# A change to a kernel

A Trainium2 kernel in raw Bass. Each change is traced through the code before it is run; then its result is given, and at the end why.

## The inputs

From the reference program:

~~~python
kernel_name = 'mk_seq_postln_d1_jaxref_r8_e3c83c'
~~~

The reference program's inputs, by name, type and shape:

~~~text
L0_attn_hidden_states: float32 [8, 512, 256]
L0_attn_W_qkvz: float32 [256, 12288]
L0_attn_W_ba: float32 [256, 64]
L0_attn_conv_weight: float32 [8192, 4]
L0_attn_A_log: float32 [32]
L0_attn_dt_bias: float32 [32]
L0_attn_norm_weight: float32 [128]
L0_attn_W_out: float32 [4096, 256]
L0_ffn_W_up: float32 [1024, 256]
L0_ffn_W_gate: float32 [1024, 256]
L0_ffn_W_down: float32 [256, 1024]
~~~

## The kernel

This version passes the check below. Parts that the changes do not touch are left out, as marked.

~~~python
import numpy as np
import concourse.bass as bass
from concourse import mybir
from contextlib import ExitStack
B, S, H = 8, 512, 256
NK, R, D = 16, 2, 128
NV = NK * R
KT = H // 128
C = 128
NC = S // C
NB = B * NC
NU = NC * R
TAPS = 4
WCOL = 2 * D + 2 * R * D
ITS = NK * B
LEVELS = 6
E = 1024
ET = E // 128
ESC = 256.0
KINDS = 3
SMALL = NC * KINDS * R
EPS, LN_EPS, TERN_EPS = 1e-6, 1e-5, 1e-8
f32, f16, bf16, u16 = mybir.dt.float32, mybir.dt.float16, mybir.dt.bfloat16, mybir.dt.uint16
ALU, ACT, AX = mybir.AluOpType, mybir.ActivationFunctionType, mybir.AxisListType
ds = bass.ds
class Signal:
    def __init__(self, nc, ctx, name, per=1):
        self.sem, self.per = ctx.enter_context(nc.semaphore(name)), per
    def wait(self, engine, it, n):
        if isinstance(it, int) and it < 0:
            return
        engine.wait_ge(self.sem, it * self.per + n)
def build(nc, io):
    with ExitStack() as ctx:
        def sb(name, shape, dt=f32):
            return ctx.enter_context(nc.sbuf_tensor(name, shape, dt))
# ... lines 37 to 40 left out
        with ExitStack() as attention:
            def sa(name, shape, dt=f32):
                return attention.enter_context(nc.sbuf_tensor(name, shape, dt))
# ... lines 44 to 50 left out
def gates(nc, io, m):
    yacc, ident, wout, vec, cw, rows_dram = (m[k] for k in ("yacc", "ident", "wout", "vec", "cw", "rows_dram"))
    with ExitStack() as ctx:
        def sb(name, shape, dt=f32):
            return ctx.enter_context(nc.sbuf_tensor(name, shape, dt))
        def signal(name, per=1):
            return Signal(nc, ctx, name, per)
# ... lines 58 to 86 left out
        turn_mm, turn_out, rows_out, chain = signal("g_turn_mm"), signal("g_turn_out"), signal("g_rows_out", 16), signal("g_chain")
# ... lines 88 to 119 left out
        def _(pe):
            pe.wait_ge(consts_in.sem, LOADED)
            def project(b):
# ... lines 123 to 149 left out
        def _(act):
# ... lines 151 to 155 left out
            nc.scalar.activation(e[:, :, :, :], e[:, :, :, :], ACT.Exp, scale=-1.0).then_inc(exp_abs.sem, 1)
# ... lines 157 to 164 left out
            for g in range(NTURN):
                w, n0 = g % 2, g // 2 * 4
                act.wait_ge(turn_mm.sem, g + 1)
                nc.scalar.activation(rows[:, w, n0 * C:(n0 + 4) * C], pt[g % 2][0:3 * NV, 0:4 * C],
                                     ACT.Copy).then_inc(turn_out.sem, 1)
        @block.vector
        def _(ve):
            links = [0]
            def link(ins):
                links[0] += 1
                ins.then_inc(chain.sem, 1)
                ve.wait_ge(chain.sem, links[0])
# ... lines 177 to 190 left out
            nc.vector.tensor_tensor(aa, aa, dtb[:, None, :].broadcast_to([128, NB, NV]), ALU.add).then_inc(x_ready.sem, 1)
# ... lines 192 to 207 left out
            nc.vector.scalar_tensor_tensor(out=graw[:, :, :], in0=sp_[:, :, 1, :], scalar=-1.0,
                                           in1=na[:, None, :].broadcast_to([128, NB, NV]),
                                           op0=ALU.mult, op1=ALU.mult).then_inc(graw_ready.sem, 1)
# ... lines 211 to 216 left out
            link(nc.vector.scalar_tensor_tensor(out=hj[:, :, :], in0=sp_[:, :, 0, :], scalar=-1.0, in1=gs[:, :, :],
                                                op0=ALU.mult, op1=ALU.subtract))
            nc.vector.tensor_tensor(dl[:, :, :], hj[:, :, :], gl[:, :, :], ALU.add).then_inc(dl_ready.sem, 1)
            for w, src in enumerate((hj, gs)):
                link(nc.vector.tensor_copy(parts[:, :, w, 0, :], src[:, :, :]))
                link(nc.vector.tensor_tensor(r1[:, :, :], src[:, :, :], parts[:, :, w, 0, :], ALU.subtract))
                link(nc.vector.tensor_copy(parts[:, :, w, 1, :], r1[:, :, :]))
                link(nc.vector.tensor_tensor(r1[:, :, :], r1[:, :, :], parts[:, :, w, 1, :], ALU.subtract))
# ... lines 225 to 227 left out
def delta_rule(nc, io, m):
    yacc, ident, wout, vec, cw, rows_dram = (m[k] for k in ("yacc", "ident", "wout", "vec", "cw", "rows_dram"))
    with ExitStack() as ctx:
        def sb(name, shape, dt=f32):
            return ctx.enter_context(nc.sbuf_tensor(name, shape, dt))
        def signal(name, per=1):
            return Signal(nc, ctx, name, per)
        ident16 = sb("ident16", [128, 128], f16)
# ... lines 236 to 238 left out
        masks = sb("masks", [128, LEVELS, 128], u16)
        mask2 = sb("mask2", [128, 128], f16)
# ... lines 241 to 243 left out
        small = [sb(f"small{p}", [128, NC, KINDS, R]) for p in range(2)]
# ... lines 245 to 247 left out
        conv = [sb(f"conv{c}", [128, S]) for c in range(4)]
        junk = sb("junk", [128, 4 * NC, C], bf16)
        ssq = sb("ssq", [128, 2, NC])
        ssqe = sb("ssqe", [128, 2, NC])
        rn = sb("rn", [128, 2, NC])
        tokn = [sb(f"tokn{c}", [128, NC, D]) for c in range(2)]
        kq = [sb(f"kq{p}", [128, NC, 2, C]) for p in range(2)]
        vt = [sb(f"vt{p}", [128, NC, R, D]) for p in range(2)]
        zs = [sb(f"zs{p}", [128, NC, R, D]) for p in range(2)]
        kw = [sb(f"kw{p}", [128, NC, R, D]) for p in range(2)]
        et = sb("et", [128, NU, C])
        a32 = sb("a32", [128, NU, C])
# ... lines 260 to 266 stand in the diff
        attn = [sb(f"attn{p}", [128, NU, C]) for p in range(2)]
        st = sb("st", [128, R, D])
        res = sb("res", [128, R, D])
        yb = sb("yb", [128, R, D])
        qe = sb("qe", [128, R, D])
        xo = sb("xo", [128, NC, R, D])
        rs = sb("rs", [128, NU])
        rse = sb("rse", [128, NU])
        rr = sb("rr", [128, NU])
        xt = sb("xt", [128, NU, C])
        pa = [ctx.enter_context(nc.psum_tensor(f"pa{i}", [128, 512], f32)) for i in range(4)]
        pb = [ctx.enter_context(nc.psum_tensor(f"pb{i}", [128, 512], f32)) for i in range(4)]
# ... lines 279 to 282 left out
        def four(bank):
            return bank[:, :].rearrange("p (n c) -> p n c", n=4)
        def group(t, g):
            return t[:, 4 * g:4 * g + 4, :]
        def per_head(x):
            return x[:, :, None, :].broadcast_to([128, 2, R, C])
        consts_in, made, preset = signal("consts_in", 16), signal("made"), signal("preset")
        w_in, x_in, small_ready = signal("w_in", 16), signal("x_in", 16), signal("small_ready")
        rows_in = [signal(f"rows_in{p}", 32) for p in range(2)]
        proj_mm, tap_first, tapped, silued, z_ready = signal("proj_mm", 6), signal("tap_first", 4), signal("tapped", 12), signal("silued", 4), signal("z_ready", 2)
        turn_mm, squares, eps_in, rnorm, normed = signal("turn_mm", 4), signal("squares", 2), signal("eps_in", 2), signal("rnorm", 2), signal("normed", 2)
        back_mm, kq_ready, vt_ready, kw_ready = signal("back_mm", 2), signal("kq_ready", 2), signal("vt_ready", 2), signal("kw_ready", 2)
        gram_mm, decay_mm, decay_ready, attn_ready, sys_ready, sys_diag, sys_neg = (
            signal(n, 2) for n in ("gram_mm", "decay_mm", "decay_ready", "attn_ready", "sys_ready", "sys_diag", "sys_neg"))
# ... lines 297 to 303 stand in the diff
        gated, o_squares, o_eps, o_rnorm, o_normed, o_turn_mm, xt_ready, out_mm, added = (
            signal(n, 2) for n in ("gated", "o_squares", "o_eps", "o_rnorm", "o_normed", "o_turn_mm", "xt_ready", "out_mm", "added"))
        passed = [signal(f"passed{i}") for i in range(2)]
        block = ctx.enter_context(nc.Block())
        NCONST = 4
        MADE = 6
        @block.sync
        def _(sp):
# ... lines 312 to 315 left out
            def load(a, p):
# ... lines 317 to 320 left out
                decay_mm.wait(sp, a - 2, 2)
# ... lines 322 to 331 left out
        def late(*names):
            return [("late", *name) for name in names]
        def early(*names):
            return [("early", *name) for name in names]
        def back(*names):
            return [("back", *name) for name in names]
        g0, g1 = 0, 1
        K, Q, V0, V1 = range(4)
        def level(l, *between):
# ... lines 341 to 364 stand in the diff
            def step(s, p, streams=("late", "early", "back")):
                at = {"late": (s, p), "early": (s + 1, 1 - p), "back": (s - 1, 1 - p)}
                for stream, stage, n in ORDER:
                    if stream in streams and stage in parts:
                        parts[stage](*at[stream], n)
            step(-1, 1, ("early",))
            step(0, 0, ("late", "early"))
            step(1, 1)
            with engine.Fori(1, ITS // 2 - 1) as j:
                step(2 * j, 0)
                step(2 * j + 1, 1)
            step(LAST - 1, 0)
            step(LAST, 1, ("late", "back"))
            step(LAST + 1, 0, ("back",))
        proj_bank = (pb[0], pb[1], pb[2], pa[0], pa[2], pa[1])
        turn_bank = (pb[0], pb[1], pa[3], pb[2])
# ... lines 381 to 383 left out
        def _(pe):
            made.wait(pe, 0, MADE)
            def project(a, p, c):
                if c == K:
# ... lines 388 to 390 left out
                if c == Q:
                    o_ready.wait(pe, a - 2, NC)
                if c == V0:
                    st_ready.wait(pe, a - 2, NC - 1)
                if c == V1:
                    resid_ready.wait(pe, a - 1, 1)
                for k in range(KT):
                    last = nc.tensor.matmul(proj_bank[c][:, :], wb[:, k, c * D:(c + 1) * D], xb[:, k, :],
                                            start=(k == 0), stop=(k == KT - 1))
                last.then_inc(proj_mm.sem, 1)
            def project_z(a, p, g):
                (resid_ready if g == 0 else inv_ready).wait(pe, a - 1, 2 if g == 0 else 1)
                for n in range(2):
                    for k in range(KT):
                        last = nc.tensor.matmul(proj_bank[4 + g][:, n * R * D:(n + 1) * R * D],
                                                xb[:, k, (2 * g + n) * C:(2 * g + n + 1) * C],
                                                wb[:, k, 4 * D:4 * D + R * D], start=(k == 0), stop=(k == KT - 1))
                last.then_inc(proj_mm.sem, 1)
            def turn(a, p, c):
                silued.wait(pe, a, c + 1)
                if c == V0:
                    inv_ready.wait(pe, a - 1, 2)
# ... lines 413 to 415 left out
            def back_turn(a, p, c):
                normed.wait(pe, a, c + 1)
# ... lines 418 to 420 left out
            def gram(a, p, g):
                kq_ready.wait(pe, a, 2)
                if g == 0:
                    tapped.wait(pe, a, convolved(V1))
                else:
                    z_ready.wait(pe, a, 2)
                for n in range(2):
                    nn = 2 * g + n
                    last = nc.tensor.matmul(pa[g][:, n * 2 * C:(n + 1) * 2 * C], kq[p][:, nn, 0, :],
                                            kq[p][:, nn, :, :], start=True, stop=True)
                last.then_inc(gram_mm.sem, 1)
            def decay_product(a, p, g):
                if g == 0:
                    rows_in[p].wait(pe, a // 2, 32)
                    added.wait(pe, a - 3, 2)
                else:
                    decay_ready.wait(pe, a, 1)
                nc.tensor.matmul(pb[3][:, :], identb[:, :], neg[:, :, :].rearrange("p u c -> p (u c)"),
                                 start=True, stop=True)
                for n in range(2):
                    for h in range(R):
                        u = n * R + h
                        last = nc.tensor.matmul(pb[3][:, u * C:(u + 1) * C], lrow[p][:, h, 2 * g + n, :],
                                                rrow[p][:, h, 2 * g + n, :], start=False, stop=True,
                                                skip_group_check=True)
                last.then_inc(decay_mm.sem, 1)
            def t_first(a, p, g):
                u_first.wait(pe, a, g + 1)
                if g == 0:
                    attn_ready.wait(pe, a, 1)
                else:
                    z_ready.wait(pe, a, 1)
                for u in range(4):
                    last = nc.tensor.transpose(pa[2 * g][:, :].bitcast(f16)[:, u * C:(u + 1) * C],
                                               u16_[:, 4 * g + u, :], ident16[:, :])
                last.then_inc(t_first_mm.sem, 1)
            def p_product(a, p, l):
                for g in range(2):
                    t_ready[g].wait(pe, a, l + 1)
                    if l == 0 and g == 0:
                        attn_ready.wait(pe, a, 2)
                    if l == 0 and g == 1:
                        vt_ready.wait(pe, a, 1)
                    for u in range(4):
                        last = nc.tensor.matmul(pa[2 * g + 1][:, u * C:(u + 1) * C], an16[:, 4 * g + u, :],
                                                t16_[:, 4 * g + u, :], start=True, stop=True)
                    last.then_inc(p_mm.sem, 1)
            def ut_product(a, p, i):
                l, g = i // 2, i % 2
                p_ready.wait(pe, a, i + 1)
                if l:
                    u_ready[g].wait(pe, a, l)
                for u in range(4):
                    last = nc.tensor.matmul(pa[2 * g + 1][:, u * C:(u + 1) * C], u16_[:, 4 * g + u, :],
                                            pl[l][:, 4 * g + u, :], start=True, stop=True)
                last.then_inc(t_mm.sem, 1)
                for u in range(4):
                    last = nc.tensor.matmul(pa[2 * g][:, u * C:(u + 1) * C], pl[l][:, 4 * g + u, :], u16_[:, 4 * g + u, :],
                                            start=True, stop=True)
                last.then_inc(u_mm.sem, 1)
# ... lines 481 to 489 stand in the diff
                for u in range(4):
                    last = nc.tensor.matmul(pa[2 * g + 1][:, u * C:(u + 1) * C], e16[:, 4 * g + u, :],
                                            u16_[:, 4 * g + u, :], start=True, stop=True)
                last.then_inc(fix_mm.sem, 1)
            def keys_state(b, p, n):
                st_ready.wait(pe, b, n)
                y_ready.wait(pe, b, n)
                nc.tensor.matmul(pb[0][:, 0:R * D], kq[p][:, n, 0, :], st[:, :, :], start=True, stop=True)\
                    .then_inc(ks_mm.sem, 1)
            def queries_state(b, p, n):
                st_ready.wait(pe, b, n)
                o_ready.wait(pe, b, n)
                nc.tensor.matmul(pb[1][:, 0:R * D], kq[p][:, n, 1, :], st[:, :, :], start=True, stop=True)\
                    .then_inc(qs_mm.sem, 1)
            def y(b, p, n):
                res_ready.wait(pe, b, n + 1)
                if n == 0:
                    inv_ready.wait(pe, b, 2)
                    if more(b):
                        kq_ready.wait(pe, b + 1, 1)
                for h in range(R):
                    last = nc.tensor.matmul(pb[0][:, h * D:(h + 1) * D], u32[p][:, unit(n, h), :], res[:, h, :],
                                            start=True, stop=True)
                last.then_inc(y_mm.sem, 1)
            def update_product(b, p, n):
# ... lines 515 to 519 left out
                else:
                    st_ready.wait(pe, b, n)
                for h in range(R):
                    last = nc.tensor.matmul(pb[2][:, h * D:(h + 1) * D], kw[p][:, n, h, :], yb[:, h, :],
                                            start=True, stop=True)
                last.then_inc(upd_mm.sem, 1)
            def intra_product(b, p, n):
                y_ready.wait(pe, b, n + 1)
                if n == 0:
                    attn_ready.wait(pe, b, 2)
# ... lines 530 to 533 left out
                for h in range(R):
                    last = nc.tensor.matmul(pb[1][:, h * D:(h + 1) * D], attn[p][:, unit(n, h), :], yb[:, h, :],
                                            start=True, stop=True)
                last.then_inc(intra_mm.sem, 1)
            def o_turn(b, p, g):
                o_normed.wait(pe, b, g + 1)
                if g:
                    added.wait(pe, b, 1)
                elif not isinstance(b, int) or b + 2 <= LAST:
                    decay_ready.wait(pe, b + 2, 2)
                else:
                    added.wait(pe, b - 1, 2)
                for u in range(4):
                    last = nc.tensor.transpose(pb[3][:, u * C:(u + 1) * C], xo[:, 2 * g + u // R, u % R, :], ident[:, :])
                last.then_inc(o_turn_mm.sem, 1)
            def out_product(b, p, g):
                xt_ready.wait(pe, b, g + 1)
                for i in range(2):
                    for h in range(R):
                        last = nc.tensor.matmul(pb[3][:, i * H:(i + 1) * H], xt[:, unit(2 * g + i, h), :],
                                                wout[:, ds((b // B) * R + h, 1), :].rearrange("p a n -> p (a n)"),
                                                start=(h == 0), stop=(h == R - 1))
                last.then_inc(out_mm.sem, 1)
            steps(pe, project=project, project_z=project_z, turn=turn, back=back_turn, gram=gram, decay_mm=decay_product,
                  t_first=t_first, p_mm=p_product, ut_mm=ut_product, resid_mm=resid_product, fix_mm=fix_product,
                  ks_mm=keys_state, qs_mm=queries_state, y=y, update_mm=update_product, intra_mm=intra_product, o_turn=o_turn,
                  out_mm=out_product)
        @block.scalar
        def _(act):
            made.wait(act, 0, MADE)
            def tap(a, p, c):
                if c == K:
# ... lines 566 to 568 left out
                nc.scalar.activation(conv[c][:, :], proj_bank[c][:, :], ACT.Copy,
                                     scale=cws[p][:, c * TAPS + 3:c * TAPS + 4]).then_inc(tap_first.sem, 1)
            def silu(a, p, c):
                tapped.wait(act, a, convolved(c))
                nc.scalar.activation(conv[c][:, :], conv[c][:, :], ACT.Silu).then_inc(silued.sem, 1)
# ... lines 574 to 578 left out
            def norm_squares(a, p, c):
                turn_mm.wait(act, a, c + 1)
                for n in range(NC):
                    last = nc.scalar.activation(junk[:, c * NC + n, :], turn_bank[c][:, n * C:(n + 1) * C], ACT.Square,
                                                scale=1.0 if c == K else float(D) ** 0.5, accum_out=ssq[:, c, n:n + 1])
                last.then_inc(squares.sem, 1)
            def values(a, p, h):
                turn_mm.wait(act, a, h + 3)
                res_ready.wait(act, a - 2, NC)
                nc.scalar.activation(vt[p][:, :, h, :], four(turn_bank[V0 + h]), ACT.Copy).then_inc(vt_ready.sem, 1)
            def keys_queries(a, p, c):
                back_mm.wait(act, a, c + 1)
                qs_mm.wait(act, a - 2, 3)
                nc.scalar.activation(kq[p][:, :, c, :], four(turn_bank[c]), ACT.Copy).then_inc(kq_ready.sem, 1)
            def decay(a, p, g):
                decay_mm.wait(act, a, g + 1)
                attn_ready.wait(act, a - 1, 2)
                nc.scalar.activation(group(et, g), four(pb[3]), ACT.Exp).then_inc(decay_ready.sem, 1)
            def negate(a, p, g):
                sys_diag.wait(act, a, g + 1)
                nc.scalar.activation(group(an16, g), group(a32, g), ACT.Copy, scale=-1.0).then_inc(sys_neg.sem, 1)
            def t_first(a, p, g):
                if g == 1:
                    t_first_mm.wait(act, a, 2)
                    nc.scalar.activation(group(t16_, 1), pa[2][:, :].bitcast(f16)[:, 0:512].rearrange("p (u c) -> p u c", u=4),
                                         ACT.Copy).then_inc(t_ready[1].sem, 1)
            def ut(a, p, l):
# ... lines 606 to 612 stand in the diff
            def y_copy(b, p, n):
                y_mm.wait(act, b, n + 1)
                if n:
                    intra_mm.wait(act, b, n)
                else:
                    intra_mm.wait(act, b - 1, NC)
                nc.scalar.activation(yb[:, :, :], pb[0][:, 0:R * D].rearrange("p (h d) -> p h d", h=R), ACT.Copy)\
                    .then_inc(y_ready.sem, 1)
            def q_part(b, p, n):
                qs_mm.wait(act, b, n)
                o_ready.wait(act, b, n)
                for h in range(R):
                    last = nc.scalar.activation(qe[:, h, :], pb[1][:, h * D:(h + 1) * D], ACT.Copy,
                                                scale=small[p][:, n, 0, h:h + 1])
                last.then_inc(qe_ready.sem, 1)
            def o_square(b, p, g):
                gated.wait(act, b, g + 1)
                for u in range(4):
                    last = nc.scalar.activation(junk[:, 2 * NC + 4 * g + u, :], xo[:, 2 * g + u // R, u % R, :], ACT.Square,
                                                scale=float(D) ** -0.5, accum_out=rs[:, 4 * g + u:4 * g + u + 1])
                last.then_inc(o_squares.sem, 1)
            def x_copy(b, p, g):
                o_turn_mm.wait(act, b, g + 1)
                nc.scalar.activation(group(xt, g), four(pb[3]), ACT.Copy).then_inc(xt_ready.sem, 1)
            steps(act, tap=tap, silu=silu, z=z, squares=norm_squares, vt=values, kq=keys_queries, decay=decay,
                  negate=negate, t_first=t_first, ut=ut, y_copy=y_copy, q_part=q_part, o_square=o_square, x_copy=x_copy)
        @block.vector
        def _(ve):
            for q in range(2):
                nc.vector.memset(lrow[q][:, :, :, :], 1.0)
                nc.vector.memset(rrow[q][:, :, :, :], 1.0).then_inc(made.sem, 1)
            nc.vector.tensor_copy(ident16[:, :], ident[:, :]).then_inc(made.sem, 1)
            nc.vector.tensor_copy(identb[:, :], ident[:, :]).then_inc(made.sem, 1)
            nc.vector.tensor_scalar(ident_esc[:, :], ident[:, :], ESC, None, ALU.mult).then_inc(made.sem, 1)
            consts_in.wait(ve, 0, 16 * NCONST)
            nc.vector.tensor_copy(neg[:, :, :], et[:, 0:1, :].broadcast_to([128, 4, C])).then_inc(made.sem, 1)
            made.wait(ve, 0, MADE)
            preset.wait(ve, 0, LEVELS)
            def convolve(a, p, i):
                part, back = i // 3, i % 3 + 1
                for c in (2 * part, 2 * part + 1):
                    if back == 1:
                        tap_first.wait(ve, a, c + 1)
                    else:
                        tapped.wait(ve, a, 6 * part + 2 * (back - 2) + (c % 2) + 1)
                    nc.vector.scalar_tensor_tensor(
                        out=conv[c][:, back:S], in0=proj_bank[c][:, 0:S - back],
                        scalar=cws[p][:, c * TAPS + 3 - back:c * TAPS + 4 - back], in1=conv[c][:, back:S],
                        op0=ALU.mult, op1=ALU.add).then_inc(tapped.sem, 1)
            def norm(a, p, c):
                rnorm.wait(ve, a, c + 1)
                if c == K:
                    kw_ready.wait(ve, a - 1, 2)
                nc.vector.tensor_tensor(tokn[c][:, :, :], four(turn_bank[c]),
                                        rn[:, c, :, None].broadcast_to([128, NC, C]), ALU.mult).then_inc(normed.sem, 1)
            def by_decay(out, g, which):
                grams = pa[g][:, :].rearrange("p (n w c) -> p n w c", n=2, w=2)
                return nc.vector.tensor_tensor(group(out, g).rearrange("p (n h) c -> p n h c", h=R), per_head(grams[:, :, which, :]),
                                               group(et, g).rearrange("p (n h) c -> p n h c", h=R), ALU.mult)
            def system(a, p, g):
                decay_ready.wait(ve, a, g + 1)
                gram_mm.wait(ve, a, g + 1)
                by_decay(a32, g, 0).then_inc(sys_ready.sem, 1)
            def attention(a, p, g):
                intra_mm.wait(ve, a - 2, NC)
                by_decay(attn[p], g, 1).then_inc(attn_ready.sem, 1)
            def first(a, p, g):
                sys_neg.wait(ve, a, g + 1)
                nc.vector.tensor_tensor(group(u16_, g), group(an16, g),
                                        mask2[:, None, :].broadcast_to([128, 4, C]), ALU.mult).then_inc(u_first.sem, 1)
            def t_first(a, p, g):
                if g == 0:
                    t_first_mm.wait(ve, a, 1)
                    nc.vector.tensor_copy(group(t16_, 0), pa[0][:, :].bitcast(f16)[:, 0:512].rearrange("p (u c) -> p u c", u=4))\
                        .then_inc(t_ready[0].sem, 1)
            def factor(a, p, l):
                for g in range(2):
                    p_mm.wait(ve, a, 2 * l + g + 1)
                    ve.sem_inc(passed[0].sem, 1)
                    nc.vector.copy_predicated(group(pl[l], g), masks[:, l:l + 1, :].broadcast_to([128, 4, C]),
# ... lines 693 to 702 stand in the diff
                fix_mm.wait(ve, a, g + 1)
                y_mm.wait(ve, a - 2, NC)
                nc.vector.scalar_tensor_tensor(out=group(u32[p], g), in0=four(pa[2 * g + 1]), scalar=1.0 / ESC,
                                               in1=group(u16_, g), op0=ALU.mult, op1=ALU.add).then_inc(inv_ready.sem, 1)
            def residual(b, p, n):
                if n == 0:
                    vt_ready.wait(ve, b, 2)
                    y_mm.wait(ve, b - 1, NC)
                    nc.vector.tensor_scalar(res[:, :, :], vt[p][:, 0, :, :], -1.0, None, ALU.mult).then_inc(res_ready.sem, 1)
                    return
                ks_mm.wait(ve, b, n)
                for h in range(R):
                    last = nc.vector.scalar_tensor_tensor(out=res[:, h, :], in0=pb[0][:, h * D:(h + 1) * D],
                                                          scalar=small[p][:, n, 0, h:h + 1], in1=vt[p][:, n, h, :],
                                                          op0=ALU.mult, op1=ALU.subtract)
                last.then_inc(res_ready.sem, 1)
            def y(b, p, n):
                if n == 0:
                    residual(b, p, 0)
            def state(b, p, n):
                upd_mm.wait(ve, b, n + 1)
                if n == 0:
                    nc.vector.tensor_scalar(st[:, :, :].rearrange("p h d -> p (h d)"), pb[2][:, 0:R * D], -1.0, None,
                                            ALU.mult).then_inc(st_ready.sem, 1)
                else:
                    st_ready.wait(ve, b, n)
                    for h in range(R):
                        last = nc.vector.scalar_tensor_tensor(out=st[:, h, :], in0=st[:, h, :],
                                                              scalar=small[p][:, n, 2, h:h + 1],
                                                              in1=pb[2][:, h * D:(h + 1) * D],
                                                              op0=ALU.mult, op1=ALU.subtract)
                    last.then_inc(st_ready.sem, 1)
            def output(b, p, n):
                intra_mm.wait(ve, b, n + 1)
                if n == 0:
                    o_turn_mm.wait(ve, b - 1, 2)
                    nc.vector.tensor_scalar(xo[:, 0, :, :].rearrange("p h d -> p (h d)"), pb[1][:, 0:R * D], -1.0, None,
                                            ALU.mult).then_inc(o_ready.sem, 1)
                else:
                    qe_ready.wait(ve, b, n)
                    nc.vector.tensor_tensor(xo[:, n, :, :], qe[:, :, :], pb[1][:, 0:R * D].rearrange("p (h d) -> p h d", h=R),
                                            ALU.subtract).then_inc(o_ready.sem, 1)
            def o_norm(b, p, g):
                o_rnorm.wait(ve, b, g + 1)
                x = xo[:, 2 * g:2 * g + 2, :, :].rearrange("p n h d -> p (n h) d")
                nc.vector.tensor_tensor(x, x, rr[:, 4 * g:4 * g + 4, None].broadcast_to([128, 4, D]), ALU.mult)\
                    .then_inc(o_normed.sem, 1)
            def add(b, p, g):
                out_mm.wait(ve, b, g + 1)
                y = yacc[:, ds((b % B) * NC + 2 * g, 2), :]
                added.wait(ve, b - 1, 2)
                nc.vector.tensor_tensor(y, y, pb[3][:, :].rearrange("p (n h) -> p n h", n=2), ALU.add)\
                    .then_inc(added.sem, 1)
            steps(ve, conv=convolve, normed=norm, system=system, attn=attention, u_first=first, t_first=t_first, p=factor,
                  ut=ut, resid=resid, fix=fix, residual=residual, y=y, state=state, out=output, o_norm=o_norm, added=add)
        @block.gpsimd
        def _(pool):
            made.wait(pool, 0, 1)
            for q in range(LEVELS):
                nc.gpsimd.tensor_copy(pl[q][:, :, :], ident[:, None, :].broadcast_to([128, NU, C])).then_inc(preset.sem, 1)
            def factors(a, p, _):
                qe_ready.wait(pool, a - 2, 3)
                st_ready.wait(pool, a - 2, 3)
                res_ready.wait(pool, a - 2, NC)
                pool.sem_inc(passed[1].sem, 1)
                nc.gpsimd.tensor_copy(cws[p][:, :], cw[:, ds(a // B, 1), :].rearrange("p a n -> p (a n)"))
                nc.gpsimd.tensor_copy(small[p][:, :, :, :].rearrange("p n q h -> p (n q h)"),
                                      vec[:, ds(a, 1), :].rearrange("p a n -> p (a n)")).then_inc(small_ready.sem, 1)
            def rnorms(a, p, c):
                squares.wait(pool, a, c + 1)
                nc.gpsimd.tensor_tensor(ssqe[:, c, :], ssq[:, c, :], expo_eps[:, 1 + c, :], ALU.add)\
                    .then_inc(eps_in.sem, 1)
                eps_in.wait(pool, a, c + 1)
                nc.gpsimd.tensor_tensor(rn[:, c, :], ssqe[:, c, :], expo_eps[:, 0, :], ALU.pow).then_inc(rnorm.sem, 1)
            def weighted_keys(a, p, _):
                normed.wait(pool, a, 1)
                upd_mm.wait(pool, a - 2, 3)
                small_ready.wait(pool, a, 1)
                for h in range(R):
                    nc.gpsimd.tensor_tensor(kw[p][:, :, h, :], tokn[K][:, :, :],
                                            small[p][:, :, 1, h:h + 1].broadcast_to([128, NC, D]), ALU.mult)\
                        .then_inc(kw_ready.sem, 1)
            def diagonal(a, p, g):
                sys_ready.wait(pool, a, g + 1)
# ... lines 787 to 792 stand in the diff
                o_ready.wait(pool, b, 2 * g + 2)
                nc.gpsimd.tensor_tensor(x, x, zs[p][:, 2 * g:2 * g + 2, :, :], ALU.mult).then_inc(gated.sem, 1)
            def o_rnorms(b, p, g):
                o_squares.wait(pool, b, g + 1)
                nc.gpsimd.tensor_tensor(rse[:, 4 * g:4 * g + 4], rs[:, 4 * g:4 * g + 4], expo_eps[:, 3, :], ALU.add)\
                    .then_inc(o_eps.sem, 1)
# ... lines 799 to 805 stand in the diff
        def sb(name, shape, dt=f32):
            return ctx.enter_context(nc.sbuf_tensor(name, shape, dt))
        def signal(name, per=1):
            return Signal(nc, ctx, name, per)
        wug = sb("wug", [128, 2, KT, E])
        wdn = sb("wdn", [128, ET, H])
        low = sb("low", [128, 2, KT, E])
        ones = sb("fones", [128, 128])
        expo_eps = sb("fexpo_eps", [128, 5, NC])
        asum = sb("asum", [128, 3])
        scale = sb("scale", [128, 3])
# ... lines 817 to 836 left out
        w_in, made, sums, total_mm, chain, tern = (signal(f"f_{n}") for n in ("w_in", "made", "sums", "total_mm", "chain", "tern"))
        meaned, centred, vars_ready, eps_in, rstd_ready, normed = (signal(f"f_{n}", 2) for n in ("meaned", "centred", "vars", "eps", "rstd", "normed"))
        means = signal("f_means", 2)
        turn_mm, turned, up_mm, gate_mm, silued, hid_ready, down_mm, y_ready = (
            signal(*a) for a in (("f_turn_mm", 2), ("f_turned", 2), ("f_up_mm", ET), ("f_gate_mm", ET), ("f_silued", ET),
                                 ("f_hid", ET), ("f_down_mm", 2), ("f_y", 2)))
        stored = [signal(f"f_stored{p}", 16) for p in range(2)]
# ... lines 844 to 846 left out
        def _(sp):
# ... lines 848 to 851 left out
            def store(i, p):
                normed.wait(sp, i, 2)
# ... lines 854 to 869 left out
        def _(pe):
# ... lines 871 to 874 left out
            def body(i, p):
                normed.wait(pe, i, 1)
# ... lines 877 to 913 left out
        def _(act):
# ... lines 915 to 921 left out
            def body(i, p):
                squares(i, 0, xn)
                for k in range(KT):
                    turn_mm.wait(act, i, k + 1)
                    nc.scalar.activation(xnT[:, k, :], pt[:, :], ACT.Copy).then_inc(turned.sem, 1)
                for t in range(ET):
                    up_mm.wait(act, i, t + 1)
                    hid_ready.wait(act, i - 1, ET)
                    nc.scalar.activation(up[:, t, :], pu[t % 2][:, :], ACT.Silu, scale=scale[:, 0:1]).then_inc(silued.sem, 1)
# ... lines 931 to 933 left out
        def _(pool):
            w_in.wait(pool, 0, 64)
            def body(i, p):
                for w in range(2):
                    vars_ready.wait(pool, i, w + 1)
                    nc.gpsimd.tensor_tensor(vare[:, w, :], var[:, w, :], expo_eps[:, 4, :], ALU.add).then_inc(eps_in.sem, 1)
# ... lines 940 to 943 left out
        def _(ve):
            links = [0]
            def link(ins):
                links[0] += 1
                ins.then_inc(chain.sem, 1)
                ve.wait_ge(chain.sem, links[0])
            nc.vector.memset(ones[:, :], 1.0).then_inc(made.sem, 1)
            w_in.wait(ve, 0, 64)
            for q, w in enumerate((wug[:, 0], wug[:, 1], wdn[:, :, :])):
                nc.vector.tensor_reduce(asum[:, q:q + 1], w, AX.XY, ALU.add, apply_absolute_value=True).then_inc(sums.sem, 1)
# ... lines 954 to 958 left out
            for q, w in enumerate((wug[:, 0], wug[:, 1], wdn[:, :, :])):
                lo = low[:, 0, :, :] if q < 2 else low[:, 0, :, :].rearrange("p k n -> p (k n)").rearrange("p (t h) -> p t h", t=ET)
                link(nc.vector.tensor_scalar(lo, w, mhalfs[:, q:q + 1], None, ALU.is_lt))
                nc.vector.scalar_tensor_tensor(out=w, in0=w, scalar=half[:, q:q + 1], in1=lo, op0=ALU.is_gt,
                                               op1=ALU.subtract).then_inc(tern.sem, 1)
                tern.wait(ve, 0, q + 1)
            def norm(i, w, src, centre, dst):
                nc.vector.tensor_reduce(mean[:, w, :], src, AX.X, ALU.add).then_inc(meaned.sem, 1)
                meaned.wait(ve, i, w + 1)
                nc.vector.tensor_scalar(meanm[:, w, :], mean[:, w, :], 1.0 / H, None, ALU.mult).then_inc(means.sem, 1)
# ... lines 969 to 973 left out
                nc.vector.tensor_tensor(dst, centre, rstd[:, w, :, None].broadcast_to([128, NC, H]), ALU.mult)\
                    .then_inc(normed.sem, 1)
            def body(i, p):
# ... lines 977 to 979 left out
                for t in range(ET):
# ... lines 981 to 983 left out
                    nc.vector.tensor_tensor(hid[:, t, :], up[:, t, :], pv[t % 2][:, :], ALU.mult).then_inc(hid_ready.sem, 1)
                normed.wait(ve, i, 1)
# ... lines 986 to 1038 left out
~~~

## The check

Each version is built for the chip and then run in the instruction-level simulator with its race detector on. The run must end, and the outputs must be finite and agree with the reference within bounds. A version can fail by a data race, a semaphore race, a deadlock, NaN or inf, wrong values, a read of memory that it has not written, or a refusal by the build. The simulator fills memory that was never written with NaN and refuses most reads of bytes that still belong to an earlier tile.

## Change 1, to the kernel above

~~~diff
--- before.py
+++ after.py
@@ -260,7 +260,7 @@
         an16 = sb("an16", [128, NU, C], f16)
         u16_ = sb("u16", [128, NU, C], f16)
         t16_ = sb("t16", [128, NU, C], f16)
-        t32 = sb("t32", [128, NU, C])
+        an_low = sb("an_low", [128, NU, C], bf16)
         pl = [sb(f"pl{l}", [128, NU, C], f16) for l in range(LEVELS)]
         e16 = sb("e16", [128, NU, C], f16)
         u32 = [sb(f"u32{p}", [128, NU, C]) for p in range(2)]
@@ -297,7 +297,7 @@
         u_first, t_first_mm, p_mm, p_ready, t_mm, u_mm = signal("u_first", 2), signal("t_first_mm", 2), signal("p_mm", 12), signal("p_ready", 12), signal("t_mm", 12), signal("u_mm", 12)
         u_ready = [signal(f"u_ready{g}", LEVELS) for g in range(2)]
         t_ready = [signal(f"t_ready{g}", LEVELS + 1) for g in range(2)]
-        resid_mm, resid_ready, fix_mm, inv_ready = (signal(n, 2) for n in ("resid_mm", "resid_ready", "fix_mm", "inv_ready"))
+        low_ready, resid_mm, resid_ready, fix_mm, inv_ready = (signal(n, 2) for n in ("low_ready", "resid_mm", "resid_ready", "fix_mm", "inv_ready"))
         ks_mm, qs_mm, res_ready, y_mm, y_ready, upd_mm, intra_mm, qe_ready, st_ready, o_ready = (
             signal(*a) for a in (("ks_mm", 3), ("qs_mm", 3), ("res_ready", 4), ("y_mm", 4), ("y_ready", 4), ("upd_mm", 3),
                                  ("intra_mm", 4), ("qe_ready", 3), ("st_ready", 3), ("o_ready", 4)))
@@ -341,24 +341,24 @@
             chain = l < NC
             return (late(("p_mm", l)) + (back(("qs_mm", l)) if l and chain else []) + (back(("y", l), ("y_copy", l)) if chain else [])
                     + (back(("q_part", l)) if l and chain else []) + late(("p", l), ("ut_mm", 2 * l)) + (back(("update_mm", l)) if l < NC - 1 else [])
-                    + late(("ut_mm", 2 * l + 1)) + (back(("intra_mm", l)) if chain else []) + late(("ut", l))
+                    + late(("ut_mm", 2 * l + 1)) + (back(("intra_mm", l)) if chain else []) + sum(between, []) + late(("ut", l))
                     + (back(("state", l), ("ks_mm", l + 1)) if l < NC - 1 else []) + (back(("out", l)) if chain else [])
                     + (back(("residual", l + 1)) if l < NC - 1 else []))
         ORDER = (
-            level(0) + early(("decay_mm", g0)) + level(1) + early(("decay", g0)) + back(("gate", g0))
-            + early(("decay_mm", g1)) + level(2) + early(("decay", g1)) + back(("o_square", g0), ("o_rnorm", g0))
+            late(("low", g0), ("low", g1)) + level(0, early(("decay_mm", g0))) + early(("decay", g0)) + level(1, early(("decay_mm", g1))) + back(("gate", g0))
+            + early(("decay", g1)) + level(2) + back(("o_square", g0), ("o_rnorm", g0))
             + level(3) + back(("gate", g1), ("o_norm", g0)) + early(("small", 0)) + late(("p_mm", 4))
             + early(("project", K)) + late(("p", 4), ("ut_mm", 8), ("ut_mm", 9)) + early(("tap", K)) + late(("ut", 4))
             + back(("o_turn", g0), ("x_copy", g0)) + late(("p_mm", 5)) + early(("project", Q)) + late(("p", 5), ("ut_mm", 10), ("ut_mm", 11))
             + early(("tap", Q), ("conv", 0)) + late(("ut", 5)) + back(("o_square", g1), ("o_rnorm", g1)) + early(("conv", 1), ("project", V0))
-            + late(("resid_mm", g0), ("resid_mm", g1), ("resid", g0), ("resid", g1)) + early(("conv", 2), ("tap", V0)) + back(("o_norm", g1))
-            + early(("silu", K), ("silu", Q), ("project", V1)) + late(("fix_mm", g0), ("fix_mm", g1), ("fix", g0), ("fix", g1))
+            + late(("resid_mm", g0), ("resid_mm", g1), ("resid", g0), ("resid", g1)) + back(("out_mm", g0)) + early(("conv", 2), ("tap", V0)) + back(("o_norm", g1), ("added", g0))
+            + early(("silu", K), ("silu", Q)) + late(("fix_mm", g0), ("fix_mm", g1), ("fix", g0), ("fix", g1)) + early(("project", V1))
             + early(("tap", V1), ("turn", K), ("turn", Q), ("squares", K), ("squares", Q), ("conv", 3), ("project_z", g0), ("project_z", g1))
-            + early(("rnorm", K), ("rnorm", Q), ("conv", 4), ("normed", K), ("normed", Q), ("conv", 5)) + back(("out_mm", g0), ("added", g0))
-            + early(("z", g0), ("z", g1), ("back", K), ("kq", K), ("back", Q), ("kq", Q), ("kw", 0)) + back(("o_turn", g1))
-            + early(("gram", g0), ("gram", g1)) + back(("x_copy", g1)) + early(("silu", V0), ("silu", V1), ("system", g0), ("diagonal", g0), ("system", g1), ("diagonal", g1))
-            + early(("turn", V0), ("turn", V1), ("negate", g0), ("vt", 0), ("negate", g1), ("vt", 1), ("attn", g0), ("u_first", g0), ("attn", g1), ("u_first", g1))
-            + early(("t_first", g0), ("t_first", g1)) + back(("out_mm", g1), ("added", g1))
+            + early(("rnorm", K), ("rnorm", Q), ("conv", 4), ("normed", K), ("normed", Q), ("conv", 5)) + back(("o_turn", g1), ("x_copy", g1))
+            + early(("z", g0), ("z", g1), ("back", K), ("kq", K), ("back", Q), ("kq", Q), ("kw", 0))
+            + early(("gram", g0), ("gram", g1)) + early(("silu", V0), ("silu", V1), ("system", g0), ("diagonal", g0), ("system", g1), ("diagonal", g1))
+            + early(("turn", V0), ("turn", V1), ("negate", g0), ("vt", 0), ("negate", g1), ("vt", 1), ("attn", g0), ("u_first", g0), ("u_first", g1), ("attn", g1))
+            + back(("out_mm", g1)) + early(("t_first", g0), ("t_first", g1)) + back(("added", g1))
         )
         LAST = ITS - 1
         def steps(engine, **parts):
@@ -481,9 +481,11 @@
             def resid_product(a, p, g):
                 t_ready[g].wait(pe, a, LEVELS + 1)
                 u_ready[g].wait(pe, a, LEVELS)
+                low_ready.wait(pe, a, g + 1)
                 for u in range(4):
-                    last = nc.tensor.matmul(pa[2 * g][:, u * C:(u + 1) * C], a32[:, 4 * g + u, :], t32[:, 4 * g + u, :],
-                                            start=True, stop=True)
+                    for part in range(2):
+                        last = nc.tensor.matmul(pa[2 * g][:, u * C:(u + 1) * C], (an16, an_low)[part][:, 4 * g + u, :],
+                                                t16_[:, 4 * g + u, :], start=(part == 0), stop=(part == 1))
                 last.then_inc(resid_mm.sem, 1)
             def fix_product(a, p, g):
                 resid_ready.wait(pe, a, g + 1)
@@ -606,7 +608,7 @@
                 for g in range(2):
                     if g == 1:
                         t_mm.wait(act, a, 2 * l + 2)
-                        nc.scalar.activation(group(t16_ if l < LEVELS - 1 else t32, g), four(pa[2 * g + 1]), ACT.Copy)\
+                        nc.scalar.activation(group(t16_, g), four(pa[2 * g + 1]), ACT.Copy)\
                             .then_inc(t_ready[g].sem, 1)
                     u_mm.wait(act, a, 2 * l + g + 1)
                     nc.scalar.activation(group(u16_, g), four(pa[2 * g]), ACT.Copy).then_inc(u_ready[g].sem, 1)
@@ -693,10 +695,10 @@
                                               four(pa[2 * g + 1])).then_inc(p_ready.sem, 1)
             def ut(a, p, l):
                 t_mm.wait(ve, a, 2 * l + 1)
-                nc.vector.tensor_copy(group(t16_ if l < LEVELS - 1 else t32, 0), four(pa[1])).then_inc(t_ready[0].sem, 1)
+                nc.vector.tensor_copy(group(t16_, 0), four(pa[1])).then_inc(t_ready[0].sem, 1)
             def resid(a, p, g):
                 resid_mm.wait(ve, a, g + 1)
-                nc.vector.scalar_tensor_tensor(out=group(e16, g), in0=four(pa[2 * g]), scalar=-ESC,
+                nc.vector.scalar_tensor_tensor(out=group(e16, g), in0=four(pa[2 * g]), scalar=ESC,
                                                in1=ident_esc[:, None, :].broadcast_to([128, 4, C]),
                                                op0=ALU.mult, op1=ALU.add).then_inc(resid_ready.sem, 1)
             def fix(a, p, g):
@@ -787,6 +789,12 @@
                 pool.sem_inc(passed[1].sem, 1)
                 nc.gpsimd.affine_select(out=group(a32, g), in_=group(a32, g), compare_op=ALU.not_equal, fill=1.0,
                                         base=0, pattern=[[0, 4], [-1, C]], channel_multiplier=1).then_inc(sys_diag.sem, 1)
+            def low_part(a, p, g):
+                sys_neg.wait(pool, a, g + 1)
+                resid_mm.wait(pool, a - 1, 2)
+                pool.sem_inc(passed[1].sem, 1)
+                nc.gpsimd.scalar_tensor_tensor(out=group(an_low, g), in0=group(a32, g), scalar=-1.0, in1=group(an16, g),
+                                               op0=ALU.mult, op1=ALU.subtract).then_inc(low_ready.sem, 1)
             def gate(b, p, g):
                 x = xo[:, 2 * g:2 * g + 2, :, :]
                 z_ready.wait(pool, b, g + 1)
@@ -799,7 +807,7 @@
                 o_eps.wait(pool, b, g + 1)
                 nc.gpsimd.tensor_tensor(rr[:, 4 * g:4 * g + 4], rse[:, 4 * g:4 * g + 4], expo_eps[:, 0, :], ALU.pow)\
                     .then_inc(o_rnorm.sem, 1)
-            steps(pool, small=factors, rnorm=rnorms, kw=weighted_keys, diagonal=diagonal, gate=gate, o_rnorm=o_rnorms)
+            steps(pool, small=factors, rnorm=rnorms, kw=weighted_keys, diagonal=diagonal, low=low_part, gate=gate, o_rnorm=o_rnorms)
 def feed_forward(nc, io, m):
     yacc, ident = m["yacc"], m["ident"]
     with ExitStack() as ctx:
~~~

### Trace

1. The hunks, in order.
 - `t32` (f32) becomes `an_low` (bf16, `[128, NU, C]`).
 - A new signal `low_ready`, per 2.
 - `level` appends `between` before `late(("ut", l))`. `ORDER` gains `low` at the front and moves `decay_mm`, `decay`, `out_mm`, `added`, `project V1`, `o_turn g1`, `x_copy g1` and `attn g1`.
 - `resid_product` waits `low_ready` and runs `an16` then `an_low` against `t16_` into `pa[2*g]`.
 - `ut` on ACT and on DVE always writes `t16_`.
 - `resid` uses `+ESC`.
 - Pool gains `low_part`, registered as `low`.

2. Space and names. Per partition `t32` held 8·128·4 = 4096 B and `an_low` holds 2048 B, so the total falls. Every printed use of `t32` is replaced. `between` is already the starred argument of `level(l, *between)`; `sum(between, [])` joins lists and gives `[]` when empty. One more semaphore joins roughly seventy in this function, against the 256 on the core, of which some are reserved.

3. Are the new operands legal? `nc.gpsimd.scalar_tensor_tensor` takes `a32` (f32) and `an16` (f16) and writes `an_low` (bf16), all in SBUF, so GpSimd's lack of a PSUM port is not touched. The second matmul pairs a bf16 stationary with an f16 moving operand, both 2-byte floats. The Trainium skill does not say whether that mix, or this opcode on Pool, is refused; this remains a small build risk.

4. Signs. `an16` = f16(-A) and `an_low` = -A - `an16`, so their sum is -A to about 19 bits. PSUM then holds -AᵀT (with `a32` as lhsT) where it previously held +AᵀT. `resid` forms ESC·psum + ESC·I, where it formed -ESC·psum + ESC·I. The two are equal.

5. Does an f16 T spoil the correction? `fix` adds `e16`ᵀ·U/ESC to U. With U = X + d and Tᵀ = X + e, the first-order result is X + d - e. So T should carry the same rounding as U. `ut_product` makes UᵀP and PᵀU, transposes of each other, and both are now rounded to f16 on copy. Then e matches d, and precision does not get worse.

6. PSUM flags. For each u the order is part 0 with `start=True`, then part 1 with `start=False, stop=True`. Start clears the whole bank's bits, but the previous u has already finished both parts, and data is not cleared. Part 1 finds bits just set on its own 128 columns and adds. The PSUM page of the Trainium skill gives this rule, and matmuls complete in order.

7. First trips of `low_part`. Step -1 runs early only: `negate(0)` gives sys_neg = 2. Step 0: `low(0,0)` waits sys_neg ≥ 1 and `resid_mm` at -1, which returns. `low(0,1)` waits sys_neg ≥ 2. After both, low_ready = 2, and PE waits 1 then 2. In step 2j, `low` waits resid_mm ≥ 2(2j-1)+2 = 4j, reached in the previous step. Step LAST includes late, so its wait 2(LAST-1)+2 was met at LAST-1.

8. Are `a32` and `an16` stable while Pool reads them? The write of `a32` by `diagonal(a)` reaches `low(a)` through sys_diag, `negate`, sys_neg. The next write of `a32` is `system(a+1)`, which waits `gram_mm`. PE issues `gram(a+1)` after `resid_product(a)`, which waited low_ready 1 and 2. `negate(a+1)` follows `system` and `diagonal`. The same chain protects `an16` from being rewritten before `resid_product(a)` has read it. Rewriting `an_low` waits `resid_mm.wait(pool, a - 1, 2)`.

9. `t16_` now lives until the residual. Its level-5 writes wait `t_mm`, which follows on PE every `p_mm` that read the old value; `resid_product` waits `t_ready[g]` at 7. Its next writer is `t_first(a+1)`, behind `t_first_mm`, issued on PE after the residual. That is closed.

10. `pb[3]` under the new order. `decay_mm(a,0)` waits added ≥ 2(a-3)+2, so the add of job s-2 has finished reading; that add ended step s-1. `decay g0` on ACT sits after level 0, and `decay_mm g1` inside level 1 waits decay_ready 1. `decay g1` precedes `o_turn g0`, which waits `decay_ready.wait(pe, b + 2, 2)` with b+2 = s+1. Then `x_copy g0`, `out_mm g0` on xt_ready 1, and `added g0`; `o_turn g1` waits added 1; `x_copy g1`, `out_mm g1` on xt_ready 2, `added g1`. Each change of user has a wait.

11. Can the moved entries block each other? `decay g0` on ACT precedes `y_copy(1)`, but needs only `decay_mm g0`, which PE issued in level 0, and attn_ready from the prior step. `out_mm g0` needs `x_copy g0`, which ACT reaches after `ut(4)`. `added g0` comes before `fix` on DVE, and its `out_mm g0` comes before `fix_mm` on PE. `o_norm g1` ahead of it needs `o_square g1`, placed after `ut(5)`. `o_turn g1` needs that `o_norm` and `added g0`, both earlier on DVE. ACT's `x_copy g1` then waits only for PE work placed earlier. `out_mm g1` precedes `t_first` on PE, and DVE's `t_first` wait comes after it. No cycle appears.

12. `project V1` writes `pa[0]` after `resid_ready` 1; `fix_mm` uses `pa[1]` and `pa[3]`, so there is no overlap. `project_z g1` into `pa[1]` still waits inv_ready 1. For the swap of `u_first g1` and `attn g1`: `attn g1` reads `pa[1]`, first overwritten by `p_product` with `attn_ready.wait(pe, a, 2)`. `t_first g0` overwrites `pa[0]` after attn_ready 1, and `t_first g1` overwrites `pa[2]` after z_ready 1.

13. The edges. In step LAST early is absent, and `o_turn` takes `added.wait(pe, b - 1, 2)`, met in the previous step. Step LAST+1 has back only, and b-1 = LAST-1 has been added. In step 0 there is no back, and `decay_mm` for a = 1 waits on -2, which returns.

14. Weighing. The riskiest new access is Pool's read of `a32` and `an16` against the next job's writers, closed by `low_ready.wait(pe, a, g + 1)` ahead of the gram product. What is left is the operand legality of step 3, with no printed line against it. The forecast is a pass.

Verdict before the run: it passes the check (chance of passing: 86 in 100).

### Result

The version was refused by the build.

~~~text
ValueError: I-5284: Engine Pool is invalid for TensorScalarPtr instruction. Must be DVE. A scalar_tensor_tensor runs only on the Vector engine (DVE), and the compiler refuses the program. Use nc.vector.scalar_tensor_tensor
  line 810, in _: steps(pool, small=factors, rnorm=rnorms, kw=weighted_keys, diagonal=diagonal, low=low_part, gate=gate, o_rnorm=o_rnorms)
  line 371, in steps: step(0, 0, ("late", "early"))
  line 369, in step: parts[stage](*at[stream], n)
  line 796, in low_part: nc.gpsimd.scalar_tensor_tensor(out=group(an_low, g), in0=group(a32, g), scalar=-1.0, in1=group(an16, g),
~~~

## Trying a fix

Step 3 named this build risk: the `nc.gpsimd.scalar_tensor_tensor` in `low_part` is the TensorScalarPtr instruction that the build bars from Pool. The repair forms the same signed difference on DVE; one Pool `tensor_tensor` cannot form -A - `an16`. No other printed Pool call uses this operation.

~~~diff
--- before.py
+++ after.py
@@ -697,4 +697,9 @@
                 t_mm.wait(ve, a, 2 * l + 1)
                 nc.vector.tensor_copy(group(t16_, 0), four(pa[1])).then_inc(t_ready[0].sem, 1)
+            def low_part(a, p, g):
+                sys_neg.wait(ve, a, g + 1)
+                resid_mm.wait(ve, a - 1, 2)
+                nc.vector.scalar_tensor_tensor(out=group(an_low, g), in0=group(a32, g), scalar=-1.0, in1=group(an16, g),
+                                               op0=ALU.mult, op1=ALU.subtract).then_inc(low_ready.sem, 1)
             def resid(a, p, g):
                 resid_mm.wait(ve, a, g + 1)
@@ -757,5 +762,5 @@
                     .then_inc(added.sem, 1)
             steps(ve, conv=convolve, normed=norm, system=system, attn=attention, u_first=first, t_first=t_first, p=factor,
-                  ut=ut, resid=resid, fix=fix, residual=residual, y=y, state=state, out=output, o_norm=o_norm, added=add)
+                  ut=ut, low=low_part, resid=resid, fix=fix, residual=residual, y=y, state=state, out=output, o_norm=o_norm, added=add)
         @block.gpsimd
         def _(pool):
@@ -790,10 +795,4 @@
                 nc.gpsimd.affine_select(out=group(a32, g), in_=group(a32, g), compare_op=ALU.not_equal, fill=1.0,
                                         base=0, pattern=[[0, 4], [-1, C]], channel_multiplier=1).then_inc(sys_diag.sem, 1)
-            def low_part(a, p, g):
-                sys_neg.wait(pool, a, g + 1)
-                resid_mm.wait(pool, a - 1, 2)
-                pool.sem_inc(passed[1].sem, 1)
-                nc.gpsimd.scalar_tensor_tensor(out=group(an_low, g), in0=group(a32, g), scalar=-1.0, in1=group(an16, g),
-                                               op0=ALU.mult, op1=ALU.subtract).then_inc(low_ready.sem, 1)
             def gate(b, p, g):
                 x = xo[:, 2 * g:2 * g + 2, :, :]
@@ -808,5 +807,5 @@
                 nc.gpsimd.tensor_tensor(rr[:, 4 * g:4 * g + 4], rse[:, 4 * g:4 * g + 4], expo_eps[:, 0, :], ALU.pow)\
                     .then_inc(o_rnorm.sem, 1)
-            steps(pool, small=factors, rnorm=rnorms, kw=weighted_keys, diagonal=diagonal, low=low_part, gate=gate, o_rnorm=o_rnorms)
+            steps(pool, small=factors, rnorm=rnorms, kw=weighted_keys, diagonal=diagonal, gate=gate, o_rnorm=o_rnorms)
 def feed_forward(nc, io, m):
     yacc, ident = m["yacc"], m["ident"]
~~~

DVE accepts this operation, as `resid` and `fix` show. At the head of a step both waits of `low_part` rest on work of the step before, so no cycle forms. `gram` still follows `low_ready`, which protects `a32` and `an16`, and the counts stay two per job. Space is unchanged. What remains is the mixed bf16 and f16 matmul, and any race in the new order that the refusal hid; neither has a printed line against it. Chance of passing: 83 in 100.

The patched version passed the check.

The run confirms that `low_part` builds on DVE, that the bf16 and f16 matmul pair is accepted, and that the new order is clean under this check, though the patched version was not run on a chip. The patch cures the fault and keeps the split residual. It gives up running the low part on Pool beside DVE's own work. Dropping `pool.sem_inc(passed[1].sem, 1)` was not tested alone.

## Why change 1 failed

The deciding rule comes from the build's message: a `scalar_tensor_tensor` runs only on the Vector engine. Operands in SBUF do not make it legal on Pool. Before the change Pool did its two-input arithmetic with `nc.gpsimd.tensor_tensor`, and each printed `scalar_tensor_tensor` stood on `nc.vector`, which kept the kernel within the rule.

The trace in hindsight. Step 3 went wrong. It named the right instruction, but checked only memories and dtypes and then left the engine question open as "a small build risk". Step 14 dismissed it with "no printed line against it".

The kernel gave a strong hint. Pool's two-input arithmetic is `nc.gpsimd.tensor_tensor`, as in `rnorms`, `weighted_keys`, `gate` and `o_rnorms`. That pattern is evidence, not proof, but an opcode never seen on an engine deserved more than a small risk.

The other doubt in step 3, a bf16 stationary operand with an f16 moving one, did no harm: the patched version keeps that pair and passed. The deciding steps 4, 6 and 9 hold. The protection in step 8 also holds with DVE as the reader, since `resid_product` still waits for `low_ready` before the next job's `gram`.

To carry over. When a change adds an instruction on Pool, check that the opcode itself exists on that engine, and not only that its operands lie in SBUF; here `scalar_tensor_tensor` is Vector-only, and the same call is accepted on `nc.vector`.
